# A change to a kernel

A Trainium2 kernel in raw Bass. Each change is traced through the code before it is run; then its result is given, and at the end why.

## The inputs

The reference program's inputs, by name, type and shape:

~~~text
L0_attn_x: float32 [4, 1024, 256]
L0_attn_w_qkv: float32 [6144, 256]
L0_attn_w_out: float32 [256, 2048]
L0_ffn_up_kernel: float32 [256, 1024]
L0_ffn_up_bias: float32 [1024]
L0_ffn_down_kernel: float32 [1024, 256]
L0_ffn_down_bias: float32 [256]
~~~

## The kernel

This version passes the check below. Parts that the changes do not touch are left out, as marked.

~~~python
import math
from contextlib import ExitStack
import numpy as np
import concourse.bass as bass
from concourse import mybir
F32 = mybir.dt.float32
F32R = mybir.dt.float32r
U32 = mybir.dt.uint32
ACT = mybir.ActivationFunctionType
ALU = mybir.AluOpType
AXX = mybir.AxisListType.X
BATCH, SEQ, DIM = 4, 1024, 256
HEADS, HEAD = 16, 128
FF = 1024
P = 128
TOK = BATCH * SEQ
TILES = TOK // P
BT = SEQ // P
CT = DIM // P
FT = FF // P
BLOCK = 32
SCALE = 1.0 / math.sqrt(HEAD)
EPS = 1e-5
HALF = SEQ // 2
PAIRS = BATCH * HEADS // 2
PAIRS_PER_SEQ = HEADS // 2
CHUNK = 2 * P
QUARTERS = SEQ // CHUNK
SEQ_CHUNKS = HEADS * QUARTERS
PAIR_GROUPS = 12
QUAD = 32
QUADS = P // QUAD
CHUNK_MOVES = 2 * QUADS
WCOLS = 6 * HEAD
MX_COLS = 2 * DIM * FF // P
ROUNDS = PAIRS // 2
SEQ_ROUNDS = PAIRS_PER_SEQ // 2
MX_STEP = MX_COLS // ROUNDS
LN_STEP = TILES // ROUNDS
MX_HALF = MX_COLS // 2
FRONT_TILES, SPLIT = 2, 4
def layer(nc, d):
    with ExitStack() as ctx:
        def sb(name, shape, dt=F32):
            return ctx.enter_context(nc.sbuf_tensor(name, shape, dt))
        def sem(name):
            return ctx.enter_context(nc.semaphore(name))
        def pb(name, shape):
            return ctx.enter_context(nc.psum_tensor(name, shape, F32))
        w_split = nc.dram_tensor("w_qkv_parts", [PAIRS_PER_SEQ, P, 2, CT, WCOLS], F32, kind="Internal").ap()
        wo_split = nc.dram_tensor("w_out_parts", [PAIRS_PER_SEQ, P, 2, 2, DIM], F32, kind="Internal").ap()
        ident = sb("ident", [P, P])
        cos = sb("cos", [P, SEQ])
        sin = sb("sin", [P, SEQ])
        seq_parts = sb("seq_parts", [P, BATCH, 2, CT, SEQ], F32R)
        x_hi, x_lo = seq_parts[:, 0, 0], seq_parts[:, 0, 1]
        w_raw = sb("w_raw", [P, CT, WCOLS])
# ... lines 58 to 62 left out
        qk_hi, qk_lo = seq_parts[:, 1], seq_parts[:, 2]
        v_rows = sb("v_rows", [P, 2, BT - SPLIT, 2 * HEAD])
        v_hi = sb("v_hi", [P, 2, SPLIT, 2 * HEAD], F32R)
        p_hi = seq_parts[:, 3, 0].rearrange("p c s -> p (c s)")[:, 0:2 * SPLIT * CHUNK].rearrange(
            "p (s a j q) -> p s a j q", s=2, a=2 * QUADS, j=SPLIT)
        v_lo = seq_parts[:, 3, 1].rearrange("p c s -> p (c s)")[:, 0:4 * SPLIT * HEAD].rearrange(
            "p (b j d) -> p b j d", b=2, j=SPLIT)
        rope_a = sb("rope_a", [P, 2, HALF])
        rope_b = sb("rope_b", [P, 2, HALF])
        probs = sb("probs", [P, 4, SEQ])
        turned_blocks = sb("turned_blocks", [P, 2, 2, QUADS, BT, QUAD])
        keys_first = sb("keys_first", [P, 2, 2 * QUADS, BT, QUAD], F32R)
        o_hi = sb("o_hi", [P, 2, CHUNK], F32R)
        o_lo = sb("o_lo", [P, 2, CHUNK], F32R)
        y = sb("y", [P, BT, DIM])
        neg_max = sb("neg_max", [P, 16])
        row_sum = sb("row_sum", [P, 16])
        inv_sum = sb("inv_sum", [P, 16])
        ln_x = sb("ln_x", [P, LN_STEP, DIM])
        ln_xn = sb("ln_xn", [P, LN_STEP, DIM])
        ln_hi = sb("ln_hi", [P, CT, LN_STEP * P], F32R)
        ln_lo = sb("ln_lo", [P, CT, LN_STEP * P], F32R)
        ln_mean = sb("ln_mean", [P, BT])
        ln_sq = sb("ln_sq", [P, BT])
        ln_var = sb("ln_var", [P, BT])
        ln_guess = sb("ln_guess", [P, BT])
        ln_step = sb("ln_step", [P, BT])
        ln_rstd = sb("ln_rstd", [P, BT])
        minus_half = sb("minus_half", [P, BT])
# ... lines 92 to 106 left out
        s_ps = [pb(f"s_ps{i}", [P, SEQ]) for i in range(2)]
# ... lines 108 to 113 left out
        FIRST_BANKS = [w_ps[:, :], o_ps[:, :], s_ps[1][:, 0:512], s_ps[1][:, 512:1024], slot_ps[:, 0], slot_ps[:, 1],
# ... lines 115 to 118 left out
        PARTS = {"qk0": slice(0, 256), "qk1": slice(256, 512), "v": slice(512, 768)}
# ... lines 120 to 144 left out
        probs_ready = sem("probs_ready")
        blocks_turned = sem("blocks_turned")
        keys_moved = [sem(f"keys_moved{n}") for n in range(4)]
        o_ready = sem("o_ready")
# ... lines 149 to 178 left out
        bias_loaded = sem("bias_loaded")
        seq_loaded = [None] + [sem(f"seq_loaded{b}") for b in range(1, BATCH)]
        y_in_loaded = [sem(f"y_in_loaded{n}") for n in range(2)]
        y_biased = sem("y_biased")
        up_ready = sem("up_ready")
        gelu_ready = sem("gelu_ready")
        g_hi_ready = sem("g_hi_ready")
        g_lo_ready = sem("g_lo_ready")
        down_ready = sem("down_ready")
        rows_ready = sem("rows_ready")
        out_stored = [sem(f"out_stored{n}") for n in range(2)]
        block = ctx.enter_context(nc.Block())
        GROUPS = {(1, 1): (0, "qk0", 0), (2, 1): (1, "qk0", 1), (3, 1): (2, "qk0", 2), (4, 0): (3, "v", 0),
                  (4, 1): (4, "qk0", 3), (5, 0): (5, "qk1", 0), (6, 0): (6, "v", 1), (6, 1): (7, "qk1", 1),
                  (7, 0): (8, "v", 2), (7, 1): (9, "qk1", 2), (0, 0): (10, "v", 3), (0, 1): (11, "qk1", 3)}
        FIRST_LATER = {(0, 0): (9, "qk1", 2), (0, 1): (10, "qk1", 3), (1, 0): (11, "v", 3)}
        SUM_AT = {2: ("qk0", 0), 3: ("qk0", 1), 4: ("qk0", 2), 5: ("qk0", 3), 6: ("qk1", 0), 7: ("qk1", 1), 0: ("qk1", 2), 1: ("qk1", 3)}
        LOW_AT = {(k + 1) % 8: g for k, g in SUM_AT.items()}
        FIRST_GROUPS = [(m, *g) for m, g in enumerate((("qk0", 0), ("qk0", 2), ("qk0", 1), ("qk0", 3), ("v", 0), ("v", 1),
                                                       ("qk1", 0), ("v", 2), ("qk1", 1)))]
        V_TILES = (1, 2, 0, 3)
        V_SPLIT = tuple(n for n in range(4) if V_TILES[n] < SPLIT // 2)
        FRONT, BACK = slice(0, FRONT_TILES), slice(FRONT_TILES, SPLIT)
        USED = {"qk0": 5, "v": 12, "qk1": 12}
        LN_SLOT, MX_SLOT = (5, 1), (13, 1)
        MX_PARTS = {1: (2,), 4: (3,), 5: (4,), 6: (5,), 7: (6, 7), 9: (8, 9), 10: (10,), 11: (11,), 12: (12,), 15: (0, 1)}
        def group_at(k, slot, last, first=False):
            if first and (k, slot) in FIRST_LATER:
                return (*FIRST_LATER[k, slot], 0)
            g = GROUPS.get((k % 8, slot))
            if g is None:
                return None
            ahead = k // 8 + (1 if k % 8 >= 1 else 0)
            if last and ahead > 1:
                return None
            return (*g, ahead)
        def qk_number(part, n):
            return n + (4 if part == "qk1" else 0)
        def qk_slot(part, n):
            return (0 if part == "qk0" else 1), 1 - n // 2, n % 2
        PEELED = 4
        def chunk_moves(i, k):
            return (i * 4 + k // 4 + 1) * (CHUNK_MOVES * 16)
        def steps(eng, step):
            for k in range(PEELED):
                step(0, k, True, False)
            for i in range(ROUNDS - 1):
                for k in range(PEELED, PEELED + 16):
                    if k < 16:
                        step(i, k, False, False)
                    else:
                        step(i + 1, k - 16, False, False)
            for k in range(PEELED, 18):
                step(ROUNDS - 1, k, False, True)
# ... lines 233 to 235 left out
            def rounds(i, splitting):
                for k in range(PEELED, PEELED + 16):
                    if k < 16:
                        step(i, k, False, False, splitting)
                    else:
                        step(i + 1, k - 16, False, False, splitting)
# ... lines 242 to 252 left out
        G_HI = [first_g[:, n] for n in range(2)] + [g_hi[:, n, :] for n in (2, 3)]
        G_LO = [g_lo[:, n, :] for n in range(4)]
        GROUPS_FF = TOK // HALF
        GT = HALF // P
        FIRST_HALVES = (slice(0, BT // 2), slice(BT // 2, BT))
        LN_COLS = slice(0, LN_STEP)
        def ln_tile(i):
            return (i * LN_STEP + BT) % TILES
        @block.sync
        def _(sp):
            def load_part(p, pw, part, first=False):
                if not first:
                    sp.wait_ge(w_ready[part], p * 16)
                sp.dma_start(w_raw[:, :, PARTS[part]], d["w_qkv"][pw][:, :, PARTS[part]]).then_inc(w_loaded[part], 16)
            def load_wo(p, pw, h, first=False):
                if not first:
                    sp.wait_ge(wo_ready[h], p * 16)
                sp.dma_start(wo_raw[:, h, :], d["w_out"][pw][:, h, :]).then_inc(wo_loaded[h], 16)
            def store_part(p, part):
                sp.wait_ge(w_ready[part], (p + 1) * 16)
                sp.dma_start(w_split[p][:, :, :, PARTS[part]],
                             w_parts[:, :, :, PARTS[part]].bitcast(F32)).then_inc(w_stored[part], 16)
            def store_wo(p, h):
                sp.wait_ge(wo_ready[h], (p + 1) * 16)
                sp.dma_start(wo_split[p][:, h], wo_parts[:, h].bitcast(F32)).then_inc(wo_stored[h], 16)
            def reload_part(p, part):
                sp.wait_ge(w_stored[part], PAIRS_PER_SEQ * 16)
                sp.wait_ge(proj_ready, (p - 1) * PAIR_GROUPS + USED[part])
                sp.dma_start(w_parts[:, :, :, PARTS[part]].bitcast(F32),
                             w_split[p % PAIRS_PER_SEQ][:, :, :, PARTS[part]]).then_inc(w_ready[part], 16)
            def reload_wo(p, h):
                sp.wait_ge(wo_stored[h], PAIRS_PER_SEQ * 16)
                sp.wait_ge(out_ready, p * 8 - (4 if h == 0 else 0))
                sp.dma_start(wo_parts[:, h].bitcast(F32), wo_split[p % PAIRS_PER_SEQ][:, h]).then_inc(wo_ready[h], 16)
            def load_x(b, half, part):
                cols, from_cols = slice(half * HALF, (half + 1) * HALF), bass.ds(b * SEQ + half * HALF, HALF)
                sp.dma_start(seq_parts[:, 0, part, :, cols].bitcast(F32), d["xnt"][part][:, :, from_cols]).then_inc(x_ready[half], 16)
            def load_y(b, c):
                sp.dma_start(y[:, 2 * c:2 * c + 2, :], d["x"][:, bass.ds(b * BT + 2 * c, 2), :]).then_inc(y_loaded[c], 16)
            def store_y(b, c):
                sp.wait_ge(y_added, b * SEQ_CHUNKS + (SEQ_CHUNKS - QUARTERS + 1 + c))
                sp.dma_start(d["y"][:, bass.ds(b * BT + 2 * c, 2), :], y[:, 2 * c:2 * c + 2, :]).then_inc(y_stored, 16)
            def load_ln(i):
                sp.dma_start(ln_x[:, :, :], d["x"][:, bass.ds(ln_tile(i), LN_STEP), :]).then_inc(ln_loaded, 16)
            def load_mx(i):
                sp.dma_start(mx_raw[:, :], d["mx_rows"][:, bass.ds(i * MX_STEP, MX_STEP)]).then_inc(mx_loaded, 16)
            def store_ln(i):
                sp.wait_ge(ln_lo_ready, i + 1)
                tok = bass.ds(ln_tile(i) * P, LN_STEP * P)
                sp.dma_start(d["xnt"][0][:, :, tok], ln_hi[:, :, :].bitcast(F32)).then_inc(ln_stored, 16)
                sp.dma_start(d["xnt"][1][:, :, tok], ln_lo[:, :, :].bitcast(F32)).then_inc(ln_stored, 16)
            def store_mx(i):
                sp.wait_ge(mx_copied, i + 1)
                sp.dma_start(d["mx"][:, bass.ds(i * MX_STEP, MX_STEP)], mx_turned[:, :]).then_inc(mx_stored, 16)
# ... lines 307 to 311 left out
            for name, dst in (("cos", cos), ("sin", sin)):
                sp.dma_start(dst[:, :], d[name]).then_inc(const_loaded, 16)
            load_part(0, 0, "qk1", True)
            load_wo(0, 0, 0, True)
            load_wo(0, 0, 1, True)
            load_ln(0)
            load_mx(0)
            for part in ("qk0", "v", "qk1"):
                store_part(0, part)
                load_part(1, 1, part)
            store_wo(0, 0)
            load_wo(1, 1, 0)
            def move_tile(c, k, t):
                slot = k % 2
                sp.wait_ge(blocks_turned, c * 2 + t + 1)
                if t == 0 and c >= 2:
                    sp.wait_ge(o_ready, c - 1)
                for a in range(QUADS):
                    sp.dma_start(keys_first[:, slot, t * QUADS + a].rearrange("p j q -> p (j q)").bitcast(F32),
                                 turned_blocks[a * QUAD:(a + 1) * QUAD, slot, t].rearrange("p b j q -> p b (j q)")
                                 ).then_inc(keys_moved[k % 4], 16)
            def batch(b, first, last):
                for n in range(SEQ_CHUNKS):
                    p, j, k8 = b * PAIRS_PER_SEQ + n // 8, n // 8, n % 8
                    r, k = b * SEQ_ROUNDS + n // 16, n % 16
                    move_tile(b * SEQ_CHUNKS + n, n, 1)
                    if not first:
                        if 1 <= n <= QUARTERS:
# ... lines 340 to 343 left out
                    if j == PAIRS_PER_SEQ - 1 and not last:
                        if k8 == 0:
                            sp.wait_ge(ln_stored, (b + 1) * (SEQ_ROUNDS * 32))
                            sp.wait_ge(proj_ready, (b + 1) * (PAIRS_PER_SEQ * PAIR_GROUPS) - 2)
# ... lines 348 to 410 left out
            def load_seq(b):
                for part in range(2):
                    sp.dma_start(seq_parts[:, b % 3, part].bitcast(F32),
                                 d["xnt"][part][:, :, b * SEQ:(b + 1) * SEQ]).then_inc(seq_loaded[b], 16)
            def load_rows(g, n):
                sp.dma_start(y_in[:, n], d["y"][:, bass.ds(g * GT, GT), :]).then_inc(y_in_loaded[n], 16)
            def store_rows(g, n):
                sp.wait_ge(rows_ready, (g + 1) * 2)
                sp.dma_start(d["out"][:, bass.ds(g * GT, GT), :], y_out[:, n]).then_inc(out_stored[n], 16)
            sp.wait_ge(scores_ready, TOK * HEADS // P)
            load_seq(1)
            load_seq(2)
            for c in range(QUARTERS):
                store_y(BATCH - 1, c)
            sp.wait_ge(blocks_turned, TOK * HEADS // P)
            for n in range(2):
                load_rows(n, n)
# ... lines 428 to 437 left out
        def rope_slot(p, m):
            if isinstance(p, int) and p == 0 and m in (2, 3):
                first_rows = turned_blocks[:, 1].rearrange("p t b j q -> p (t b j q)")[:, (m - 2) * SEQ:(m - 1) * SEQ]
                return first_rows[:, 0:HALF], first_rows[:, HALF:SEQ]
            return rope_a[:, m % 2, :], rope_b[:, m % 2, :]
        def by_remainder(a):
            return a.rearrange("p (j k b) -> p j b k", k=QUAD, b=QUADS)
        def as_remainders(a):
            return a.rearrange("p (j b k) -> p j b k", k=QUAD, b=QUADS)
        FIRST_ROTATED = 4
        FIRST_TAKEN = (0, 2, 1, 3)
        FIRST_PIECES = [(0, slice(0, HALF)), (2, slice(0, CHUNK)), (1, slice(0, HALF)), (2, slice(CHUNK, HALF)), (3, slice(0, HALF))]
        def first_piece(n):
            m, at = FIRST_PIECES[n]
            head, kind, half = qk_slot("qk0", m)
            cols = slice(half * HALF + at.start, half * HALF + at.stop)
            a, b = rope_slot(0, m)
            total, hi, lo = a[:, at], qk_hi[:, head, kind, cols], qk_lo[:, head, kind, cols]
            if kind == 1:
                total, hi, lo = by_remainder(total), as_remainders(hi), as_remainders(lo)
            return a[:, at], b[:, at], cols, total, hi, lo
        LN_OWN = 4
        @block.gpsimd
        def _(pool):
            def rotated_sum(p, part, n):
                m = qk_number(part, n)
                half = qk_slot(part, n)[2]
                cols = slice(half * HALF, (half + 1) * HALF)
                a, b = rope_a[:, m % 2, :], rope_b[:, m % 2, :]
                pool.wait_ge(rope_in, p * 8 + m + 1)
                nc.gpsimd.tensor_tensor(a, a, cos[:, cols], ALU.mult).then_inc(rope_mult, 1)
                nc.gpsimd.tensor_tensor(b, b, sin[:, cols], ALU.mult).then_inc(rope_mult, 1)
                pool.wait_ge(rope_mult, (p * 8 + m - FIRST_ROTATED) * 2 + 2)
                nc.gpsimd.tensor_tensor(a, a, b, ALU.add).then_inc(rope_sum, 1)
            def rotated_low(p, part, n):
                m = qk_number(part, n)
                head, kind, half = qk_slot(part, n)
                cols = slice(half * HALF, (half + 1) * HALF)
                pool.wait_ge(rope_hi, p * 8 + m - FIRST_ROTATED + 1)
                total, hi, lo = rope_a[:, m % 2, :], qk_hi[:, head, kind, cols], qk_lo[:, head, kind, cols]
                if kind == 1:
                    total, hi, lo = by_remainder(total), as_remainders(hi), as_remainders(lo)
                nc.gpsimd.tensor_tensor(lo, total, hi.bitcast(F32), ALU.subtract).then_inc(qk_ready, 1)
            def probs_low(c, k):
                slot = k % 2
                pool.wait_ge(p_hi_ready, c + 1)
                low = keys_first[:, slot, :, FRONT, :]
                nc.gpsimd.tensor_tensor(low, low.bitcast(F32), p_hi[:, slot, :, FRONT, :].bitcast(F32),
                                        ALU.subtract).then_inc(p_lo_front, 1)
                low = keys_first[:, slot, :, BACK, :]
                nc.gpsimd.tensor_tensor(low, low.bitcast(F32), p_hi[:, slot, :, BACK, :].bitcast(F32),
                                        ALU.subtract).then_inc(p_lo_back, 1)
            def w_low(p, part):
                cols = PARTS[part]
                pool.wait_ge(w_hi_ready[part], p + 1)
                nc.gpsimd.tensor_tensor(w_lo[:, :, cols], w_raw[:, :, cols], w_hi[:, :, cols].bitcast(F32),
                                        ALU.subtract).then_inc(w_ready[part], 16)
            def wo_low(p, h):
                pool.wait_ge(wo_hi_ready[h], p + 1)
                nc.gpsimd.tensor_tensor(wo_lo[:, h, :], wo_raw[:, h, :], wo_hi[:, h, :].bitcast(F32),
                                        ALU.subtract).then_inc(wo_ready[h], 16)
            def guess(n, at):
                pool.wait_ge(ln_var_ready, n + 1)
                nc.gpsimd.tensor_tensor(ln_guess[:, at], ln_var[:, at], minus_half[:, at], ALU.pow).then_inc(ln_guess_ready, 1)
# ... lines 502 to 510 left out
            def step(i, k, first, last, splitting):
                c = i * 16 + k
                if k >= 16:
                    if k == 16:
                        probs_low(c - 1, k - 1)
                    return
                k8 = k % 8
                p = i * 2 + k // 8
                more_pairs = not (last and k >= 8)
                more = splitting and not (isinstance(p, int) and p + 1 >= PAIRS_PER_SEQ)
                if not (first and k == 0):
                    probs_low(c - 1, k - 1)
                if first and k == 0:
                    rotated_low(p, "qk1", 0)
                    rotated_sum(p, "qk1", 1)
                    rotated_sum(p, "qk1", 2)
                elif first and k == 1:
                    rotated_low(p, "qk1", 1)
                    rotated_low(p, "qk1", 2)
                    rotated_sum(p, "qk1", 3)
                else:
                    if k8 < 3 or more_pairs:
                        rotated_low(p if k8 < 3 else p + 1, *LOW_AT[k8])
                    if k8 < 2 or more_pairs:
                        rotated_sum(p if k8 < 2 else p + 1, *SUM_AT[k8])
                if k == 2:
                    guess(i + 2, LN_COLS)
                if k8 == 0 and more:
                    w_low(p + 1, "qk0")
                if k8 == 2 and more:
                    w_low(p + 1, "v")
                if k8 == 3 and more:
                    w_low(p + 1, "qk1")
                if k8 == 3 and splitting:
                    wo_low(p, 1)
                if k8 == 6 and more:
                    wo_low(p + 1, 0)
            steps_splitting(pool, step)
# ... lines 549 to 556 left out
        def _(act):
            def w_high(p, part, first=False):
                cols = PARTS[part]
                act.wait_ge(w_loaded[part], (p + 1) * 16)
                if not first:
                    act.wait_ge(proj_ready, (p - 1) * 12 + USED[part])
                    act.wait_ge(w_stored[part], p * 16)
                nc.scalar.activation(w_hi[:, :, cols], w_raw[:, :, cols], ACT.Copy).then_inc(w_hi_ready[part], 1)
            def wo_high(p, h, first=False):
                act.wait_ge(wo_loaded[h], (p + 1) * 16)
                if not first:
                    act.wait_ge(out_ready, p * 8 - (4 if h == 0 else 0))
                    act.wait_ge(wo_stored[h], p * 16)
                nc.scalar.activation(wo_hi[:, h, :], wo_raw[:, h, :], ACT.Copy).then_inc(wo_hi_ready[h], 1)
            def take_group(p, place, part, n, parity, bank, first=False):
                act.wait_ge(proj_ready, p * 12 + place + 1)
                if part == "v":
# ... lines 574 to 591 left out
            def rotated_high(p, part, n):
                m = qk_number(part, n)
                head, kind, half = qk_slot(part, n)
                act.wait_ge(rope_sum, p * 8 + m - FIRST_ROTATED + 1)
                total, hi = rope_a[:, m % 2, :], qk_hi[:, head, kind, half * HALF:(half + 1) * HALF]
                if kind == 1:
                    total, hi = by_remainder(total), as_remainders(hi)
                nc.scalar.activation(hi, total, ACT.Copy).then_inc(rope_hi, 1)
            def exponentials(t, k2, first=False):
                if not first:
                    act.wait_ge(blocks_turned, t - 3)
                act.wait_ge(max_ready, t + 1)
                col = k2 % 16
                nc.scalar.activation(probs[:, k2 % 4, :], s_ps[k2 % 2][:, :], ACT.Exp, bias=neg_max[:, col:col + 1],
                                     accum_out=row_sum[:, col:col + 1]).then_inc(probs_ready, 1)
            def probs_high(i, k):
                act.wait_ge(keys_moved[k % 4], chunk_moves(i, k))
                nc.scalar.activation(p_hi[:, k % 2], keys_first[:, k % 2, :, 0:SPLIT, :].bitcast(F32),
                                     ACT.Copy).then_inc(p_hi_ready, 1)
            def high_out(c, slot):
                act.wait_ge(o_ready, c + 1)
                nc.scalar.activation(o_hi[:, slot, :], o_ps[:, 0:CHUNK], ACT.Copy).then_inc(o_hi_ready, 1)
            def squares(n, x, at):
                act.wait_ge(ln_mean_ready, n + 1)
                for t in range(at.start, at.stop):
                    if t >= LN_STEP:
                        act.wait_ge(ln_sq_ready, t - LN_STEP + 1)
                    nc.scalar.activation(ln_xn[:, t % LN_STEP, :], x[:, t, :], ACT.Square, bias=ln_mean[:, t:t + 1],
                                         accum_out=ln_sq[:, t:t + 1]).then_inc(ln_sq_ready, 1)
            def mean(n, loaded):
                act.wait_ge(ln_loaded, loaded * 16)
                for t in range(LN_STEP):
                    ins = nc.scalar.activation(ln_xn[:, t, :], ln_x[:, t, :], ACT.Copy, scale=-1.0 / DIM,
                                               accum_out=ln_mean[:, t:t + 1])
                ins.then_inc(ln_mean_ready, 1)
            def normalise(n):
                act.wait_ge(ln_link, n * LN_OWN + 4)
                act.wait_ge(ln_sq_ready, (n - 2) * LN_STEP + BT + LN_STEP)
                for t in range(LN_STEP):
                    nc.scalar.activation(ln_xn[:, t, :], ln_x[:, t, :], ACT.Identity, bias=ln_mean[:, t:t + 1]).then_inc(ln_centred, 1)
                for t in range(LN_STEP):
                    act.wait_ge(ln_centred, (n - 2) * LN_STEP + t + 1)
                    ins = nc.scalar.activation(ln_xn[:, t, :], ln_xn[:, t, :], ACT.Identity, scale=ln_rstd[:, t:t + 1])
                ins.then_inc(ln_xn_ready, 1)
            def first_x_high(h):
                for c in range(CT):
                    act.wait_ge(first_turned, h * CT + c + 1)
                    cols = slice(h * HALF, (h + 1) * HALF)
                    nc.scalar.activation(x_hi[:, c, cols], s_ps[c][:, cols], ACT.Copy).then_inc(first_hi, 1)
            def first_take(m):
                place, part, n = FIRST_GROUPS[m]
                take_group(0, place, part, n, 0, FIRST_BANKS[m], True)
            def first_rotated_high(n):
                _, _, _, total, hi, _ = first_piece(n)
                act.wait_ge(first_sum, n + 1)
                nc.scalar.activation(hi, total, ACT.Copy).then_inc(first_rotated_hi, 1)
# ... lines 648 to 672 left out
            def step(i, k, first, last, splitting):
# ... lines 674 to 700 left out
                if k == 3 and not first:
                    act.wait_ge(ln_stored, i * 32)
                    act.wait_ge(mx_stored, i * 16)
                def take(slot, g):
                    take_group(i * 2 + g[3], *g[:3], g[3] % 2, slot_ps[:, slot])
                g_before = None if tail or (first and k == 0) else group_at(k - 1, 1, last, first)
# ... lines 707 to 715 left out
                if not tail:
# ... lines 717 to 720 left out
                    if k == 5:
                        normalise(i + 2)
                    if not (last and k == 15):
                        exponentials(t + 2, 2 * k + 2, first and k == 0)
                    g = group_at(k, 0, last, first)
                    if g and k % 8 != 5:
                        take(0, g)
                    if first and k == 1:
                        rotated_high(p, "qk1", 2)
                        take(1, g_before)
                    if not (last and k == 15):
                        exponentials(t + 3, 2 * k + 3, first and k == 0)
                    if g and k % 8 == 5:
                        take(0, g)
                    if last and k == 15:
                        act.wait_ge(bias_loaded, 32)
                        act.wait_ge(blocks_turned, TOK * HEADS // P - 3)
                        gelu(0, 0, True)
                        gelu(0, 1, True)
                        high_out(c - 1, 0)
                    probs_high(i, k)
            def gelu(g, f, first):
                act.wait_ge(up_ready, g * FT + f + 1)
                if not (first and f < 2):
                    act.wait_ge(g_lo_ready, g * FT + f - 1)
                nc.scalar.activation(g_full[:, f % 2, :], up_ps[f % 2], ACT.Gelu_apprx_tanh,
                                     bias=up_bias[:, f:f + 1]).then_inc(gelu_ready, 1)
            steps_splitting(act, step)
            for f in range(4, FT):
                gelu(0, f, True)
            with act.Fori(1, GROUPS_FF) as g:
                for f in range(FT):
                    gelu(g, f, False)
        @block.vector
        def _(dve):
            def row_max(t, k2):
                dve.wait_ge(scores_ready, t + 1)
                nc.vector.tensor_reduce(neg_max[:, k2 % 16:k2 % 16 + 1], s_ps[k2 % 2][:, :], AXX, ALU.max,
                                        negate=True).then_inc(max_ready, 1)
            def turn(i, k, n, first):
                if n == 0 and not (first and k < 2):
                    dve.wait_ge(keys_moved[(k - 2) % 4], chunk_moves(i, k - 2))
                if n == 0 and first and k == 1:
                    dve.wait_ge(qk_ready, 4)
                dve.wait_ge(probs_ready, (i * 16 + k) * 2 + n + 1)
                nc.vector.transpose(turned_blocks[:, k % 2, n].rearrange("p b j q -> p j b q"),
                                    probs[:, (2 * k + n) % 4, :].rearrange("p (j b q) -> p j b q", b=QUADS, q=QUAD)
                                    ).then_inc(blocks_turned, 1)
            def invert(c, k2):
                dve.wait_ge(probs_ready, c * 2 + 2)
                at = slice(k2 % 16, k2 % 16 + 2)
                nc.vector.reciprocal(inv_sum[:, at], row_sum[:, at]).then_inc(inv_ready, 1)
            def v_low(p, parity, n, bank):
                at = 2 * V_TILES[n]
                dve.wait_ge(v_ready, p * 4 + n + 1)
                nc.vector.tensor_tensor(v_lo[:, parity, at:at + 2, :], bank.rearrange("p (a b) -> p a b", a=2),
                                        v_hi[:, parity, at:at + 2, :].bitcast(F32), ALU.subtract).then_inc(v_lo_ready, 1)
            def low_out(c, slot):
                dve.wait_ge(o_hi_ready, c + 1)
                nc.vector.tensor_tensor(o_lo[:, slot, :], o_ps[:, 0:CHUNK], o_hi[:, slot, :].bitcast(F32),
                                        ALU.subtract).then_inc(o_lo_ready, 1)
            def add_out(c, k, b):
                dve.wait_ge(out_ready, c + 1)
                dve.wait_ge(inv_ready, c + 1)
                dve.wait_ge(y_loaded[k % 4], (b + 1) * 16)
                for n in range(2):
                    col = (2 * k + n) % 16
                    rows = y[:, 2 * (k % 4) + n, :]
                    last = nc.vector.scalar_tensor_tensor(rows, w_ps[:, n * DIM:(n + 1) * DIM], inv_sum[:, col:col + 1],
                                                          rows, ALU.mult, ALU.add)
                last.then_inc(y_added, 1)
            def mean(n, x, at):
                nc.vector.tensor_reduce(ln_mean[:, at], x[:, at, :], AXX, ALU.add).then_inc(ln_sum_ready, 1)
                dve.wait_ge(ln_sum_ready, n + 1)
                nc.vector.tensor_scalar(ln_mean[:, at], ln_mean[:, at], -1.0 / DIM, None, ALU.mult).then_inc(ln_mean_ready, 1)
            def variance(at, squares_before):
                dve.wait_ge(ln_sq_ready, squares_before + at.stop - at.start)
                nc.vector.tensor_scalar(ln_var[:, at], ln_sq[:, at], 1.0 / DIM, EPS, ALU.mult,
                                        ALU.add).then_inc(ln_var_ready, 1)
            def newton(n, at):
                dve.wait_ge(ln_guess_ready, n + 1)
                nc.vector.tensor_tensor(ln_step[:, at], ln_guess[:, at], ln_guess[:, at], ALU.mult).then_inc(ln_link, 1)
                dve.wait_ge(ln_link, n * LN_OWN + 1)
                nc.vector.tensor_tensor(ln_step[:, at], ln_step[:, at], ln_var[:, at], ALU.mult).then_inc(ln_link, 1)
                dve.wait_ge(ln_link, n * LN_OWN + 2)
                nc.vector.tensor_scalar(ln_step[:, at], ln_step[:, at], -0.5, 1.5, ALU.mult, ALU.add).then_inc(ln_link, 1)
                dve.wait_ge(ln_link, n * LN_OWN + 3)
                nc.vector.tensor_tensor(ln_rstd[:, at], ln_guess[:, at], ln_step[:, at], ALU.mult).then_inc(ln_link, 1)
            def normalise(n, x, out, at):
                dve.wait_ge(ln_link, n * LN_OWN + 4)
                for t in range(at.start, at.stop):
                    last = nc.vector.tensor_scalar(out[:, t, :], x[:, t, :], ln_mean[:, t:t + 1], ln_rstd[:, t:t + 1],
                                                   ALU.add, ALU.mult)
                last.then_inc(ln_xn_ready, 1)
            blocks = lambda a: a[:, :].rearrange("p (a b) -> p a b", b=BLOCK)
            wide = lambda a: a[:, :].rearrange("p (a o) -> p a o", o=1).to_broadcast([P, MX_STEP // BLOCK, BLOCK])
            MX_OWN = 17
            def quantise(i, part):
                def link(n, ins):
                    ins.then_inc(mx_link, 1)
                    dve.wait_ge(mx_link, i * MX_OWN + n)
# ... lines 822 to 861 left out
            def first_mean(h):
                dve.wait_ge(y_loaded[2 * h], 16)
                dve.wait_ge(y_loaded[2 * h + 1], 16)
                mean(h, y, FIRST_HALVES[h])
            def first_x_low(h):
                for c in range(CT):
                    dve.wait_ge(first_hi, h * CT + c + 1)
                    cols = slice(h * HALF, (h + 1) * HALF)
                    nc.vector.tensor_tensor(x_lo[:, c, cols], s_ps[c][:, cols], x_hi[:, c, cols].bitcast(F32),
                                            ALU.subtract).then_inc(x_ready[h], 16)
            def rotated_first_sum(n):
                a, b, cols, _, _, _ = first_piece(n)
                dve.wait_ge(rope_in, FIRST_TAKEN.index(FIRST_PIECES[n][0]) + 1)
                nc.vector.tensor_tensor(a, a, cos[:, cols], ALU.mult).then_inc(first_mult, 1)
                nc.vector.tensor_tensor(b, b, sin[:, cols], ALU.mult).then_inc(first_mult, 1)
                dve.wait_ge(first_mult, 2 * n + 2)
                nc.vector.tensor_tensor(a, a, b, ALU.add).then_inc(first_sum, 1)
            def rotated_first_low(n):
                _, _, _, total, hi, lo = first_piece(n)
                dve.wait_ge(first_rotated_hi, n + 1)
                ins = nc.vector.tensor_tensor(lo, total, hi.bitcast(F32), ALU.subtract)
                if n < 4:
                    ins.then_inc(first_qk_dve, 1)
                else:
                    ins.then_inc(qk_ready, 4)
# ... lines 887 to 891 left out
            variance(FIRST_HALVES[1], BT // 2)
            dve.wait_ge(w_hi_ready["qk0"], 1)
            cols = PARTS["qk0"]
            nc.vector.tensor_tensor(w_lo[:, :, cols], w_raw[:, :, cols], w_hi[:, :, cols].bitcast(F32),
                                    ALU.subtract).then_inc(w_ready["qk0"], 16)
            first_x_low(0)
            newton(1, FIRST_HALVES[1])
# ... lines 899 to 917 left out
            def step(i, k, first, last):
# ... lines 919 to 929 left out
                if k == 17 and tail:
                    dve.wait_ge(o_ready, BATCH * SEQ_CHUNKS)
                    split_gelu(0, 2, True)
                    split_gelu(0, 3, True)
# ... lines 934 to 964 left out
            def split_gelu(g, f, first):
                dve.wait_ge(gelu_ready, g * FT + f + 1)
                if not (first and f < 4):
                    dve.wait_ge(down_ready, g * FT + f - 3)
                hi, lo = G_HI[f % 4], G_LO[f % 4]
                nc.vector.tensor_copy(hi, g_full[:, f % 2, :]).then_inc(g_hi_ready, 1)
                dve.wait_ge(g_hi_ready, g * FT + f + 1)
                nc.vector.tensor_tensor(lo, g_full[:, f % 2, :], hi.bitcast(F32), ALU.subtract).then_inc(g_lo_ready, 1)
            steps(dve, step)
            def sum_rows(g, n, h, rounds):
                if h == 0:
                    dve.wait_ge(y_stored, BATCH * QUARTERS * 16)
                    dve.wait_ge(down_ready, g * FT + FT)
                    dve.wait_ge(y_biased, g + 1)
                    if not (isinstance(rounds, int) and rounds == 0):
                        dve.wait_ge(out_stored[n], rounds * 16)
                rows = slice(2 * h, 2 * h + 2)
                nc.vector.tensor_tensor(y_out[:, n, rows], y_ps[n][:, rows], y_in[:, n, rows], ALU.add).then_inc(rows_ready, 1)
            def group(b, n):
                g, first = b * 2 + n, isinstance(b, int) and b == 0 and n == 0
                for f in range(4 if first else 0, FT):
                    split_gelu(g, f, first)
                    if f in (1, 2) and not first:
                        sum_rows(g - 1, 1 - n, f - 1, b if n == 1 else b - 1)
# ... lines 989 to 997 left out
        def _(pe):
            def chain(out, terms, inc=None):
                for n, (w, m) in enumerate(terms):
                    ins = nc.tensor.matmul(out, w, m, start=(n == 0), stop=(n == len(terms) - 1))
                if inc is not None:
                    ins.then_inc(inc, 1)
# ... lines 1004 to 1021 left out
            def bank_free(i, k, slot, first, last):
                for kk in (k - 1, k - 2, k - 3, k - 4):
# ... lines 1024 to 1032 left out
                    if g:
# ... lines 1034 to 1040 left out
                        return
            def scores(k2, p, tile_ready):
                head = (k2 // 8) % 2
                if tile_ready:
                    pe.wait_ge(qk_ready, p * 8 + 4 * (head + 1))
                tile = (k2 % 8) * P
                q_hi, q_lo = qk_hi[:, head, 0, tile:tile + P], qk_lo[:, head, 0, tile:tile + P]
                for h in range(2):
                    keys = slice(h * HALF, (h + 1) * HALF)
                    k_hi, k_lo = qk_hi[:, head, 1, keys], qk_lo[:, head, 1, keys]
                    chain(s_ps[k2 % 2][:, keys], ((q_hi, k_hi), (q_hi, k_lo), (q_lo, k_hi)),
                          scores_ready if h == 1 else None)
            def values(i, k, first):
# ... lines 1054 to 1057 left out
                if k % 8 == 0:
                    pe.wait_ge(v_ready, p * 4 + 4)
                    pe.wait_ge(v_lo_ready, (p + 1) * len(V_SPLIT))
                parity, head, slot = (k // 8) % 2, (k // 4) % 2, k % 2
                cols = slice(head * HEAD, (head + 1) * HEAD)
                out = o_ps[:, 0:CHUNK]
                pe.wait_ge(p_lo_front, c + 1)
                pe.wait_ge(p_lo_back, c + 1)
                for kt in range(SPLIT):
                    nc.tensor.matmul(out, v_hi[:, parity, kt, cols], p_hi[:, slot, :, kt, :], start=(kt == 0), stop=False)
                    nc.tensor.matmul(out, v_lo[:, parity, kt, cols], p_hi[:, slot, :, kt, :], start=False, stop=False)
                for kt in range(SPLIT):
                    nc.tensor.matmul(out, v_hi[:, parity, kt, cols], keys_first[:, slot, :, kt, :], start=False, stop=False)
                for kt in range(SPLIT, BT):
                    last = nc.tensor.matmul(out, v_rows[:, parity, kt - SPLIT, cols], keys_first[:, slot, :, kt, :].bitcast(F32),
                                            start=False, stop=(kt == BT - 1))
                last.then_inc(o_ready, 1)
            def output(c, k, p, first):
                head, slot = (k // 4) % 2, k % 2
                pe.wait_ge(o_lo_ready, c + 1)
                if not first:
                    pe.wait_ge(y_added, c)
                else:
                    pe.wait_ge(v_lo_ready, len(V_SPLIT))
                if k % 4 == 0:
                    pe.wait_ge(wo_ready[head], (p + 1) * 16)
                for n in range(2):
                    rows = slice(n * P, (n + 1) * P)
                    chain(w_ps[:, n * DIM:(n + 1) * DIM],
                          ((o_hi[:, slot, rows], wo_hi[:, head, :]), (o_hi[:, slot, rows], wo_lo[:, head, :]),
                           (o_lo[:, slot, rows], wo_hi[:, head, :])), out_ready if n == 1 else None)
            down_blocks = down_w.rearrange("p (m f n) -> p m f n", m=CT, f=FT)
            seq_cols = seq_parts[:, :, :, :, :].rearrange("p b h c s -> p (b h c s)")
            def up(b, n, f):
                if b == 0 and n == 0 and f < 2:
                    if f == 0:
                        pe.wait_ge(probs_ready, TOK * HEADS // P - 1)
                        pe.wait_ge(mx_w_loaded[0], 32)
                        pe.wait_ge(x_ready[0], (BATCH + 1) * 32)
# ... lines 1097 to 1106 left out
            def down(b, n, f):
                pe.wait_ge(g_lo_ready, (b * 2 + n) * FT + f + 1)
                if f == 0 and b > 0:
                    pe.wait_ge(rows_ready, (b * 2 + n - 1) * 2)
                for t in range(GT):
                    for m, part in enumerate((G_HI, G_LO)):
                        ins = nc.tensor.matmul(y_ps[n][:, t, :], part[f % 4][:, t * P:(t + 1) * P], down_blocks[:, :, f, :],
                                               start=(f == 0 and m == 0 and t % 2 == 0),
                                               stop=(f == FT - 1 and m == 1 and t % 2 == 1))
                ins.then_inc(down_ready, 1)
            pe.wait_ge(ident_loaded, 16)
            xn_first = probs[:, 0:2, :].rearrange("p a (b c) -> p (a b) c", c=DIM)
            def first_transposes(h):
                pe.wait_ge(ln_xn_ready, h + 1)
                for c in range(CT):
                    for j in range(4):
                        at = h * HALF + j * P
                        ins = nc.tensor.transpose(s_ps[c][:, at:at + P], xn_first[:, h * 4 + j, c * P:(c + 1) * P], ident[:, :])
                    ins.then_inc(first_turned, 1)
            def first_project(m):
                _, part, n = FIRST_GROUPS[m]
                project(part, n, FIRST_BANKS[m])
            first_transposes(0)
            pe.wait_ge(w_ready["qk0"], 16)
            pe.wait_ge(x_ready[0], 32)
            first_project(0)
# ... lines 1133 to 1139 left out
            first_project(5)
            pe.wait_ge(w_ready["qk1"], 16)
            pe.wait_ge(rope_in, 2)
            first_project(6)
# ... lines 1144 to 1151 left out
            def step(i, k, first, last):
# ... lines 1153 to 1155 left out
                def next_scores(n):
                    if last and k == 15:
                        return
                    k2 = 2 * k + 2 + n
                    pe.wait_ge(probs_ready, t + n + 1)
                    scores(k2, i * 2 + k2 // 16, k2 % 8 == 0 or (first and k2 == 4))
# ... lines 1162 to 1197 left out
                elif tail and k == 16:
                    up(0, 0, 2)
                    pe.wait_ge(mx_w_loaded[1], 32)
                    pe.wait_ge(probs_ready, TOK * HEADS // P)
                    down(0, 0, 0)
                elif tail:
# ... lines 1204 to 1217 left out
            def group(b, n, final):
                for f in range(2 if b == 0 and n == 0 else 0, FT):
                    if f < FT - 2:
                        up(b, n, f + 2)
                    elif n == 0:
                        up(b, 1, f + 2 - FT)
                    elif not final:
                        up(b + 1, 0, f + 2 - FT)
                    down(b, n, f)
# ... lines 1227 to 1235 left out
def _rope_tables():
    inv = (np.float32(1.0) / np.power(np.float32(10000.0), np.arange(0, HEAD, 2, dtype=np.float32) / np.float32(HEAD))).astype(np.float32)
    angle = (np.arange(SEQ, dtype=np.float32)[None, :] * inv[:, None]).astype(np.float32)
    cos, sin = np.cos(angle.astype(np.float64)), np.sin(angle.astype(np.float64))
    return np.concatenate([cos, cos]).astype(np.float32), np.concatenate([-sin, sin]).astype(np.float32)
def build(nc, ins, outs):
    d = dict(ins)
    d["xnt"] = nc.dram_tensor("xnt_parts", [2, P, CT, TOK], F32, kind="Internal").ap()
    d["mx"] = nc.dram_tensor("mx_blocks", [P, MX_COLS], F32, kind="Internal").ap()
    d["y"] = nc.dram_tensor("x_plus_attention", [P, TILES, DIM], F32, kind="Internal").ap()
    d["out"] = outs["out"].rearrange("(t p) c -> p t c", p=P)
    d["x"] = ins["x"].rearrange("(t p) c -> p t c", p=P)
    layer(nc, d)
def kernel(L0_attn_x, L0_attn_w_qkv, L0_attn_w_out, L0_ffn_up_kernel, L0_ffn_up_bias, L0_ffn_down_kernel, L0_ffn_down_bias):
    import concourse.bacc as bacc
    from concourse.bass_utils import run_bass_kernel_spmd
    A = np.ascontiguousarray
    cos, sin = _rope_tables()
    w = np.asarray(L0_attn_w_qkv).reshape(3, HEADS // 2, 2, HEAD, CT, P)
    cols = [w[0, :, 0], w[1, :, 0], w[0, :, 1], w[1, :, 1], w[2, :, 0], w[2, :, 1]]
# ... lines 1256 to 1269 left out
    ins = {n: nc.dram_tensor(f"in_{n}", a.shape, mybir.dt.from_np(a.dtype), kind="ExternalInput").ap() for n, a in arrays.items()}
    outs = {"out": nc.dram_tensor("out_dram", (TOK, DIM), F32, kind="ExternalOutput").ap()}
# ... lines 1272 to 1275 left out
~~~

## The check

Each version is built for the chip and then run in the instruction-level simulator with its race detector on. The run must end, and the outputs must be finite and agree with the reference within bounds. A version can fail by a data race, a semaphore race, a deadlock, NaN or inf, wrong values, a read of memory that it has not written, or a refusal by the build. The simulator fills memory that was never written with NaN and refuses most reads of bytes that still belong to an earlier tile.

## Change 1, to the kernel above

~~~diff
--- before.py
+++ after.py
@@ -39,6 +39,7 @@
 LN_STEP = TILES // ROUNDS
 MX_HALF = MX_COLS // 2
 FRONT_TILES, SPLIT = 2, 4
+KEY_SLOTS, PROB_SLOTS = 3, 3
 def layer(nc, d):
     with ExitStack() as ctx:
         def sb(name, shape, dt=F32):
@@ -69,9 +70,9 @@
             "p (b j d) -> p b j d", b=2, j=SPLIT)
         rope_a = sb("rope_a", [P, 2, HALF])
         rope_b = sb("rope_b", [P, 2, HALF])
-        probs = sb("probs", [P, 4, SEQ])
+        probs = sb("probs", [P, PROB_SLOTS, SEQ])
         turned_blocks = sb("turned_blocks", [P, 2, 2, QUADS, BT, QUAD])
-        keys_first = sb("keys_first", [P, 2, 2 * QUADS, BT, QUAD], F32R)
+        keys_first = sb("keys_first", [P, KEY_SLOTS, 2 * QUADS, BT, QUAD], F32R)
         o_hi = sb("o_hi", [P, 2, CHUNK], F32R)
         o_lo = sb("o_lo", [P, 2, CHUNK], F32R)
         y = sb("y", [P, BT, DIM])
@@ -191,7 +192,7 @@
         GROUPS = {(1, 1): (0, "qk0", 0), (2, 1): (1, "qk0", 1), (3, 1): (2, "qk0", 2), (4, 0): (3, "v", 0),
                   (4, 1): (4, "qk0", 3), (5, 0): (5, "qk1", 0), (6, 0): (6, "v", 1), (6, 1): (7, "qk1", 1),
                   (7, 0): (8, "v", 2), (7, 1): (9, "qk1", 2), (0, 0): (10, "v", 3), (0, 1): (11, "qk1", 3)}
-        FIRST_LATER = {(0, 0): (9, "qk1", 2), (0, 1): (10, "qk1", 3), (1, 0): (11, "v", 3)}
+        FIRST_LATER = {(0, 0): (9, "qk1", 2, 0), (0, 1): (10, "qk1", 3, 0), (1, 0): (11, "v", 3, 0), (1, 1): None, (2, 0): (0, "qk0", 0, 1)}
         SUM_AT = {2: ("qk0", 0), 3: ("qk0", 1), 4: ("qk0", 2), 5: ("qk0", 3), 6: ("qk1", 0), 7: ("qk1", 1), 0: ("qk1", 2), 1: ("qk1", 3)}
         LOW_AT = {(k + 1) % 8: g for k, g in SUM_AT.items()}
         FIRST_GROUPS = [(m, *g) for m, g in enumerate((("qk0", 0), ("qk0", 2), ("qk0", 1), ("qk0", 3), ("v", 0), ("v", 1),
@@ -204,7 +205,7 @@
         MX_PARTS = {1: (2,), 4: (3,), 5: (4,), 6: (5,), 7: (6, 7), 9: (8, 9), 10: (10,), 11: (11,), 12: (12,), 15: (0, 1)}
         def group_at(k, slot, last, first=False):
             if first and (k, slot) in FIRST_LATER:
-                return (*FIRST_LATER[k, slot], 0)
+                return FIRST_LATER[k, slot]
             g = GROUPS.get((k % 8, slot))
             if g is None:
                 return None
@@ -324,10 +325,10 @@
             def move_tile(c, k, t):
                 slot = k % 2
                 sp.wait_ge(blocks_turned, c * 2 + t + 1)
-                if t == 0 and c >= 2:
-                    sp.wait_ge(o_ready, c - 1)
+                if t == 0 and c >= KEY_SLOTS:
+                    sp.wait_ge(o_ready, c - KEY_SLOTS + 1)
                 for a in range(QUADS):
-                    sp.dma_start(keys_first[:, slot, t * QUADS + a].rearrange("p j q -> p (j q)").bitcast(F32),
+                    sp.dma_start(keys_first[:, c % KEY_SLOTS, t * QUADS + a].rearrange("p j q -> p (j q)").bitcast(F32),
                                  turned_blocks[a * QUAD:(a + 1) * QUAD, slot, t].rearrange("p b j q -> p b (j q)")
                                  ).then_inc(keys_moved[k % 4], 16)
             def batch(b, first, last):
@@ -481,10 +482,10 @@
             def probs_low(c, k):
                 slot = k % 2
                 pool.wait_ge(p_hi_ready, c + 1)
-                low = keys_first[:, slot, :, FRONT, :]
+                low = keys_first[:, c % KEY_SLOTS, :, FRONT, :]
                 nc.gpsimd.tensor_tensor(low, low.bitcast(F32), p_hi[:, slot, :, FRONT, :].bitcast(F32),
                                         ALU.subtract).then_inc(p_lo_front, 1)
-                low = keys_first[:, slot, :, BACK, :]
+                low = keys_first[:, c % KEY_SLOTS, :, BACK, :]
                 nc.gpsimd.tensor_tensor(low, low.bitcast(F32), p_hi[:, slot, :, BACK, :].bitcast(F32),
                                         ALU.subtract).then_inc(p_lo_back, 1)
             def w_low(p, part):
@@ -527,6 +528,7 @@
                 elif first and k == 1:
                     rotated_low(p, "qk1", 1)
                     rotated_low(p, "qk1", 2)
+                    w_low(p + 1, "qk0")
                     rotated_sum(p, "qk1", 3)
                 else:
                     if k8 < 3 or more_pairs:
@@ -535,7 +537,7 @@
                         rotated_sum(p if k8 < 2 else p + 1, *SUM_AT[k8])
                 if k == 2:
                     guess(i + 2, LN_COLS)
-                if k8 == 0 and more:
+                if k8 == 0 and more and not first:
                     w_low(p + 1, "qk0")
                 if k8 == 2 and more:
                     w_low(p + 1, "v")
@@ -598,15 +600,15 @@
                     total, hi = by_remainder(total), as_remainders(hi)
                 nc.scalar.activation(hi, total, ACT.Copy).then_inc(rope_hi, 1)
             def exponentials(t, k2, first=False):
-                if not first:
-                    act.wait_ge(blocks_turned, t - 3)
+                if t >= PROB_SLOTS:
+                    act.wait_ge(blocks_turned, t - PROB_SLOTS + 1)
                 act.wait_ge(max_ready, t + 1)
                 col = k2 % 16
-                nc.scalar.activation(probs[:, k2 % 4, :], s_ps[k2 % 2][:, :], ACT.Exp, bias=neg_max[:, col:col + 1],
+                nc.scalar.activation(probs[:, t % PROB_SLOTS, :], s_ps[k2 % 2][:, :], ACT.Exp, bias=neg_max[:, col:col + 1],
                                      accum_out=row_sum[:, col:col + 1]).then_inc(probs_ready, 1)
             def probs_high(i, k):
                 act.wait_ge(keys_moved[k % 4], chunk_moves(i, k))
-                nc.scalar.activation(p_hi[:, k % 2], keys_first[:, k % 2, :, 0:SPLIT, :].bitcast(F32),
+                nc.scalar.activation(p_hi[:, k % 2], keys_first[:, (i * 16 + k) % KEY_SLOTS, :, 0:SPLIT, :].bitcast(F32),
                                      ACT.Copy).then_inc(p_hi_ready, 1)
             def high_out(c, slot):
                 act.wait_ge(o_ready, c + 1)
@@ -727,9 +729,10 @@
                         take(0, g)
                     if first and k == 1:
                         rotated_high(p, "qk1", 2)
-                        take(1, g_before)
                     if not (last and k == 15):
                         exponentials(t + 3, 2 * k + 3, first and k == 0)
+                    if first and k == 1:
+                        take(1, g_before)
                     if g and k % 8 == 5:
                         take(0, g)
                     if last and k == 15:
@@ -764,7 +767,7 @@
                     dve.wait_ge(qk_ready, 4)
                 dve.wait_ge(probs_ready, (i * 16 + k) * 2 + n + 1)
                 nc.vector.transpose(turned_blocks[:, k % 2, n].rearrange("p b j q -> p j b q"),
-                                    probs[:, (2 * k + n) % 4, :].rearrange("p (j b q) -> p j b q", b=QUADS, q=QUAD)
+                                    probs[:, ((i * 16 + k) * 2 + n) % PROB_SLOTS, :].rearrange("p (j b q) -> p j b q", b=QUADS, q=QUAD)
                                     ).then_inc(blocks_turned, 1)
             def invert(c, k2):
                 dve.wait_ge(probs_ready, c * 2 + 2)
@@ -1067,9 +1070,9 @@
                     nc.tensor.matmul(out, v_hi[:, parity, kt, cols], p_hi[:, slot, :, kt, :], start=(kt == 0), stop=False)
                     nc.tensor.matmul(out, v_lo[:, parity, kt, cols], p_hi[:, slot, :, kt, :], start=False, stop=False)
                 for kt in range(SPLIT):
-                    nc.tensor.matmul(out, v_hi[:, parity, kt, cols], keys_first[:, slot, :, kt, :], start=False, stop=False)
+                    nc.tensor.matmul(out, v_hi[:, parity, kt, cols], keys_first[:, c % KEY_SLOTS, :, kt, :], start=False, stop=False)
                 for kt in range(SPLIT, BT):
-                    last = nc.tensor.matmul(out, v_rows[:, parity, kt - SPLIT, cols], keys_first[:, slot, :, kt, :].bitcast(F32),
+                    last = nc.tensor.matmul(out, v_rows[:, parity, kt - SPLIT, cols], keys_first[:, c % KEY_SLOTS, :, kt, :].bitcast(F32),
                                             start=False, stop=(kt == BT - 1))
                 last.then_inc(o_ready, 1)
             def output(c, k, p, first):
~~~

### Trace

1. Hunks, in order.
 - New constants `KEY_SLOTS, PROB_SLOTS = 3, 3`.
 - `probs` goes from 4 to 3 slots; `keys_first` goes from 2 to 3.
 - `FIRST_LATER` and `group_at`: tuples carry `ahead`; (1,1) becomes None and (2,0) becomes (0,"qk0",0,1).
 - `move_tile`: the `o_ready` wait is relaxed, and the slot is `c % KEY_SLOTS`.
 - `probs_low`: `keys_first` slot.
 - Pool `step`: first `w_low(p + 1, "qk0")` moves from k=0 to k=1.
 - `exponentials`: wait on `blocks_turned` and `probs` slot.
 - `probs_high`: `keys_first` slot.
 - ACT `step`: `take(1, g_before)` moves behind the second exponential at k=1.
 - `turn`: `probs` slot.
 - `values`: `keys_first` slot.

2. Sizes. A `probs` slot is 1024 fp32, 4 KiB, so `probs` shrinks from 16 to 12 KiB. A `keys_first` slot is 8*8*32*4 = 8 KiB, so it grows from 16 to 24 KiB. The net growth is 4 KiB per partition. The whole total cannot be formed, since allocations are left out. `xn_first = probs[:, 0:2, :]` still fits in 3 slots.

3. `keys_first` reuse. Chunk c=3 goes to slot 0, last held by chunk 0. `move_tile(3,..,0)` waits `o_ready >= 1`, so `values` of chunk 0 is complete. For c=100 (slot 1) the wait is 98, so chunk 97 (slot 1) is done. For c=255 (slot 0) the wait is 253, so chunk 252 (slot 0) is done. Chunks 0 to 2 find fresh slots. `probs_high`, `probs_low` and both matmul loops use the same c modulo 3, with `i * 16 + k` equal to c. The t=1 half follows t=0 by the sp program, whose exact placement of t=0 is left out (batch). Slots agree.

4. `p_hi` keeps two slots. Previously `keys_moved` for c implied `o_ready >= c - 1`, so `values(c-2)`, the last reader of slot c%2, had finished. Now it implies only `o_ready >= c - 2`. Is `probs_high(c)` still ordered after `values(c-2)`? `high_out(c', ..)` on ACT waits `o_ready >= c' + 1`. At c=255 the extra printed `high_out(c - 1, 0)` handles chunk 254 ahead of `probs_high`, which suggests that an ordinary step c handles c-2 earlier in the same step. That call is left out (step). If it stands there, ACT has waited `o_ready >= c - 1` and the old order survives. This suspicion leans closed, without a printed line to close it.

5. `keys_moved[k % 4]`. Could chunk c+4 add to the semaphore while a wait on chunk c is pending? Its moves need `blocks_turned` of c+4, which follows DVE's `turn` of c+2, where `keys_moved` of c is waited. Its t=0 move also needs `o_ready >= c + 2`, behind `probs_high(c)`. Values stay unambiguous.

6. `probs` reuse by exponentials. `exponentials(t)` writes slot t%3 after `blocks_turned >= t - 2`, meaning that tile t-3 has been transposed. For t=3 the wait is 1; for t=300 it is 298; for t=511 (slot 1) it is 509, so tile 508 (slot 1) is read out. `turn` reads `(c*2 + n) % 3`, the same index. Does the tighter wait close a cycle? At step 0, tile 3 needs `turn` of tile 0, which needs only `probs_ready >= 1`. At step 1, tile 5 needs `turn` of tile 2, which needs `probs_ready >= 3` and `qk_ready >= 4`; both come from earlier work. In later steps tile 2k+3 needs tile 2k turned, whose exponential is in the previous step and whose `keys_moved` wait is two chunks back. No cycle shows in the printed lines.

7. First-round projections. The old tuple plus 0 equals the new tuple for the three old entries. (2,0) carries ahead=1, so ACT takes group 12+0 with `proj_ready >= 13`, after group 11 at (1,0). Nothing is dropped: (1,1) held exactly that group. `w_low(1,"qk0")` runs once, at k=1, because `not first` bars k=0 and the branch is first-only. Pool reaches it after `rotated_low(.., 2)`, which needs ACT's `rotated_high`, placed before the moved `take`. `rotated_sum(.., 3)` comes after it and needs the moved `take`, which depends on exponential 5 only. The bank choice is partly left out (bank_free).

8. Other users of slots released by tile number. At the last k=15, ACT waits `blocks_turned >= TOK * HEADS // P - 3` = 512-3 = 509, then issues `gelu(0, 0, True)` and `gelu(0, 1, True)`, writing `g_full`. What does 509 protect? It is exactly the old `t - 3` at t=512: the slot of an imaginary tile 512. With four slots that is slot 0, last used by tile 508, and count 509 says that tile 508 is turned. `g_full` is 2*512 fp32, the size of one `probs` slot. A transpose reads only `probs`; its output `turned_blocks` is still read by DMAs after the count, so that buffer could not be freed this way. The definition of `g_full` is left out, but the wait is explained by `g_full` lying over `probs` slot 0.

9. With three slots, tile 508 is in slot 1, 509 in slot 2, 510 in slot 0 and 511 in slot 1. Tile 510 is written to slot 0 by the exponential at k=14 and read by `turn` of chunk 255, n=0, which raises `blocks_turned` to 511. ACT at k=15 waits only 509 before the gelu writes. Does another line order it? `up_ready` comes from `up(0,0,f)`, whose printed wait is `probs_ready >= 511`: tile 510 produced, not turned. `probs_high` of chunk 254 needs tile 509 turned, count 510. `high_out(254)` comes after the gelu calls. None gives 511. On that layout the ACT write meets the DVE read of the same slot unordered; the Trainium skill's architecture page says that engines run in parallel and order themselves only through semaphores.

10. Weighing. The ring indices, the key slots and the first-round regrouping hold. `p_hi` rests on a `high_out` not printed. The tail wait of 509 was sized for four slots and was not changed with the ring. The layout is inferred, since the alias is left out, so some chance of passing remains. The forecast is a data race at the last step between `gelu(0, 0, True)` and the transpose of tile 510, ahead of any wrong value it would cause.

Verdict before the run: it fails with a data race (chance of passing: 36 in 100).

### Result

The version failed with a data race.

~~~text
RaceCondition: Single-core race (core 0)
WRITE(probs) without proper synchronization with prior op READ(probs) which is DVE instruction #2546, but this WRITE is only synchronized with DVE instructions through #2542.
Prior Instruction I-17049 : DVE StreamTranspose wait:S[probs_ready]>=511 out=[dt.float32@turned_blocks_set+2048:[[4096, 128], [32, 8], [256, 4], [1, 32]]] in=[dt.float32@probs_set:[[3072, 128], [1, 1024]]]  update:S[blocks_turned]++1
Current Instruction I-11394 : ACT Activation wait:S[up_ready]>=1 out=[dt.float32@probs_set:[[3072, 128], [1, 512]]] in=[dt.float32@s_ps0_set:[[1024, 128], [1, 512]], dt.float32@up_bias_set:[[8, 128], [1, 1]], 1, 0] func=ActivationFunctionType.Gelu_apprx_tanh  update:S[gelu_ready]++1
~~~

## Trying a fix

Step 9 found it: the prior read, waiting for `probs_ready` 511, is the transpose of tile 510. The writer is `gelu(0, 0, True)` in slot 0, behind the unchanged count 509. The repair must demand 511 there, before both gelus.

~~~diff
--- before.py
+++ after.py
@@ -738,5 +738,5 @@
                     if last and k == 15:
                         act.wait_ge(bias_loaded, 32)
-                        act.wait_ge(blocks_turned, TOK * HEADS // P - 3)
+                        act.wait_ge(blocks_turned, TOK * HEADS // P - 1)
                         gelu(0, 0, True)
                         gelu(0, 1, True)
~~~

Count 511 says that tile 510, the last holder of slot 0, is turned. An ordinary step makes ACT wait for the same tile, at `exponentials(t + 3)`, so a deadlock is unlikely. The open risk is `keys_first`: chunk 255 now lies in slot 0 instead of slot 1, and a left-out tail buffer over that ring may be released for the old slots. A pass is more likely than not. Chance of passing: 66 in 100.

The patched version passed the check.

The run confirms that 511 is enough and that the tail still ends without a deadlock; the patched version was not run on a chip. The patch cures the fault, keeps the whole change, and gives up the overlap of the two gelus with the transpose of tile 510, which was the race. The forecast's doubt about a left-out tail buffer over `keys_first` was a guess; this run bore none of it out.

## Why change 1 failed

A wait that frees a slot for another buffer has to count the read of that slot's last holder, unless something else already orders the write after that read. With four slots slot 0 ended with tile 508 (508 % 4 = 0), so 509 protected the gelu writes.

The rule comes from the message and the Trainium skill's architecture page: engines run in parallel, ordered only through semaphores. A chip can be harmed, since gelu values could replace probabilities before the transpose reads them (not run).

The trace in hindsight. The forecast of the trace was right, by the right cause. Steps 8 and 9 decided it. Both rested on the left-out `g_full` definition; the gelu's `out=[dt.float32@probs_set` confirms that it lies over `probs`.

Step 7 is too narrow in "which depends on exponential 5 only": `take_group` also waits for `proj_ready` at `p * 12 + place + 1`, here 11. That wait holds nothing up, because `take(0, g)` of group 11 has already waited for 12 earlier in the same ACT step.

Step 4 rested on an unprinted `high_out`. The patched version keeps three key slots, two `p_hi` slots and the regrouping of step 7, so its pass settles, in the build and the simulator, that doubt, the cycle question of step 6 and the space total that step 2 could not form.

To carry over. When a ring of slots changes its count, recompute every literal wait that frees a slot for another buffer lying over it, here the tail wait before `gelu(0, 0, True)`, by finding the last tile modulo the new count in that slot.
